# A change to a kernel

A Trainium2 kernel in Tile for eight cores. Each change is traced through the code before it is run; then its result is given, and at the end why.

## The inputs

From the reference program:

~~~python
kernel_name = 'mk_cond_seq_d2_seqx_r4_2fb039'
~~~

The reference program's inputs, by name, type and shape, before any split over the cores:

~~~text
x: bfloat16 [32, 256, 256]
cond_1024: bfloat16 [32, 256]
L0_cond_norm1_w: bfloat16 [256]
L0_cond_film1_w: bfloat16 [256, 512]
L0_cond_film1_b: bfloat16 [512]
L0_cond_q_w: bfloat16 [256, 256]
L0_cond_q_b: bfloat16 [256]
L0_cond_k_w: bfloat16 [256, 256]
L0_cond_k_b: bfloat16 [256]
L0_cond_v_w: bfloat16 [256, 256]
L0_cond_v_b: bfloat16 [256]
L0_cond_proj_w: bfloat16 [256, 256]
L0_cond_proj_b: bfloat16 [256]
L0_cond_norm2_w: bfloat16 [256]
L0_cond_film2_w: bfloat16 [256, 512]
L0_cond_film2_b: bfloat16 [512]
L0_cond_mlp_w1: bfloat16 [256, 1024]
L0_cond_mlp_b1: bfloat16 [1024]
L0_cond_mlp_w2: bfloat16 [1024, 256]
L0_cond_mlp_b2: bfloat16 [256]
L1_cond_w_ada: bfloat16 [256, 1536]
L1_cond_b_ada: bfloat16 [1536]
L1_cond_w_qkv: bfloat16 [256, 768]
L1_cond_w_proj: bfloat16 [256, 256]
L1_cond_b_proj: bfloat16 [256]
L1_cond_w_mlp1: bfloat16 [256, 1024]
L1_cond_b_mlp1: bfloat16 [1024]
L1_cond_w_mlp2: bfloat16 [1024, 256]
L1_cond_b_mlp2: bfloat16 [256]
~~~

## The kernel

This version passes the check below.

~~~python
from contextlib import ExitStack
from concourse import mybir
from concourse.libnrt import PhysicalAddress
from concourse.masks import make_identity
from concourse.replica_groups import get_dma_mask_from_physical, logical_to_physical_core_id
F32 = mybir.dt.float32
BF = mybir.dt.bfloat16
AF = mybir.ActivationFunctionType
ALU = mybir.AluOpType
AX = mybir.AxisListType
POOL = mybir.EngineType.Pool
NOSYNC = mybir.DependencyInfo(mybir.DependencyClass.NoSync, mybir.DependencyReason.DATA)
NB = 4
T = 256
EPS = 1e-6
def input_shard_spec():
    c = ("core_a", "core_b", "hbm")
    return {"x": (c, None, None), "cond_1024": (c, None)}
LAT = {"T": 190, "A": 190, "V": 150, "P": 150, "D": 0}
SAME = {"T": 0, "A": 140, "V": 100, "P": 60}
TABLE_LOAD = 1283
SCARCE = {"T": 1, "A": 1, "V": 1, "P": 0.2}
SLACK = 0.5
class Slot:
    def __init__(self, plan, kind):
        self.plan, self.kind, self.left, self.end, self.bank = plan, kind, 0, 0.0, None
    def f32(self):
        b = self.plan.psum[:, self.bank, :]
        return b
    def pair(self):
        return self.plan.psum[:, self.bank : self.bank + 2, :]
    def bf16(self):
        return self.plan.psum[:, self.bank, :].bitcast(BF)
class Op:
    __slots__ = ("opts", "fn", "deps", "users", "slot", "phase", "bonus", "prio", "lift", "gate", "start", "end", "eng", "first", "idx")
class Plan:
    KINDS = {
        "any": [(b,) for b in (4, 5, 6, 7, 0, 1, 2, 3)],
        "up": [(b,) for b in (0, 1, 2, 3)],
        "one": [(b,) for b in (4, 5, 6, 7)],
        "pair": [(0, 1), (2, 3)],
    }
    def __init__(self, psum):
        self.psum, self.ops, self.writer, self.lift = psum, [], {}, 0
    def slot(self, kind):
        return Slot(self, kind)
    def op(self, opts, fn, r=(), w=(), slot=None, phase=None, gate=None, bonus=0, after=()):
        o = Op()
        o.opts = dict(opts) if not isinstance(opts, tuple) else {opts[0]: opts[1]}
        o.fn, o.slot, o.phase, o.bonus, o.lift, o.gate = fn, slot, phase, bonus, self.lift, gate
        o.deps = []
        for k in r:
            for d in self.writer[k]:
                if d not in o.deps:
                    o.deps.append(d)
        for d in after:
            if d not in o.deps:
                o.deps.append(d)
        for k in w:
            self.writer.setdefault(k, []).append(o)
        o.users, o.start, o.end, o.eng = [], None, None, None
        o.idx = len(self.ops)
        o.first = False
        if slot is not None:
            if not slot.left:
                o.first = True
            slot.left += 1
        for d in o.deps:
            d.users.append(o)
        self.ops.append(o)
        return o
    def load(self, key, t):
        o = self.op(("D", 0), None, w=(key,))
        o.start = o.end = t
        o.eng = "D"
    def order(self):
        phases, gates, work = {}, {}, {}
        for o in self.ops:
            if o.phase is not None:
                phases[o.phase] = phases.get(o.phase, 0) + 1
                work[o.phase] = work.get(o.phase, TABLE_LOAD) + min(o.opts.values())
            if o.gate is not None:
                gates[o.gate] = gates.get(o.gate, 0) + 1
        for o in reversed(self.ops):
            c = min(o.opts.values())
            rest = max([u.prio + LAT[min(o.opts, key=o.opts.get)] for u in o.users], default=0)
            if o.phase is not None:
                rest = max(rest, sum(w for p, w in work.items() if p > o.phase))
            o.prio = c + o.bonus + rest
        holders = [None] * 8
        cur_phase = min(phases)
        free = {"T": 0.0, "A": 0.0, "V": 0.0, "P": 0.0}
        waiting = {o: sum(1 for d in o.deps if d.eng is None) for o in self.ops if o.eng is None}
        ready = [o for o, n in waiting.items() if n == 0]
        for o in self.ops:
            o.prio += o.lift
        done = []
        def slot_time(o):
            best = None
            for banks in self.KINDS[o.slot.kind]:
                t = 0.0
                for b in banks:
                    h = holders[b]
                    if h is not None:
                        if h.left:
                            t = None
                            break
                        t = max(t, h.end)
                if t is not None and (best is None or t < best[0]):
                    best = (t, banks)
            return best
        while ready:
            urgent = max(o.prio for o in ready)
            best_by_eng = {}
            for o in ready:
                if o.phase is not None and o.phase > cur_phase:
                    continue
                if o.gate is not None and any(n for g, n in gates.items() if g < o.gate):
                    continue
                sl = None
                if o.first:
                    sl = slot_time(o)
                    if sl is None:
                        continue
                ways = []
                for e, c in o.opts.items():
                    t = free[e]
                    for d in o.deps:
                        t = max(t, d.end + (LAT[d.eng] if d.eng != e else SAME[e]))
                    if sl:
                        t = max(t, sl[0] + 200)
                    ways.append((t + c, t, e, c))
                limit = min(ways)[0] + SLACK * (urgent - o.prio)
                _, t, e, c = min((x for x in ways if x[0] <= limit), key=lambda x: (SCARCE[x[2]] * x[3], x[0]))
                key = (max(t, free[e] + 40), -o.prio, o.idx)
                if e not in best_by_eng or key < best_by_eng[e][0]:
                    best_by_eng[e] = (key, o, t, c, sl)
            assert best_by_eng, "no operation can start"
            e = min(best_by_eng, key=lambda x: best_by_eng[x][2])
            _, o, t, c, sl = best_by_eng[e]
            o.start, o.end, o.eng = t, t + c, e
            free[e] = o.end
            if o.phase is not None:
                phases[o.phase] -= 1
                if not phases[o.phase]:
                    later = [p for p in phases if p > cur_phase]
                    if o.phase == cur_phase and later:
                        cur_phase = min(later)
                        sw = Op()
                        sw.start, sw.eng, sw.idx, sw.fn = free["A"], "A", o.idx, self.tables[cur_phase]
                        free["A"] += TABLE_LOAD
                        sw.end = free["A"]
                        done.append(sw)
            if o.gate is not None:
                gates[o.gate] -= 1
            if o.slot is not None:
                if o.first:
                    o.slot.bank = sl[1][0]
                    for b in sl[1]:
                        holders[b] = o.slot
                o.slot.left -= 1
                o.slot.end = max(o.slot.end, o.end)
            done.append(o)
            ready.remove(o)
            for u in o.users:
                waiting[u] -= 1
                if not waiting[u]:
                    ready.append(u)
        assert not any(waiting.values()), "operations left over"
        return sorted(done, key=lambda o: (o.start, o.idx))
    def issue(self, keep_warm):
        first = True
        for o in self.order():
            if o.eng == "T" and first:
                keep_warm(int((o.start - 500.0) / 107))
                first = False
            o.fn(o.eng)
            if self.mark is not None and o is self.mark:
                self.at_mark()
def act_cost(n, ptrs=0, sbuf=False):
    return 50 + 0.8333 * n + 93 * ptrs + (43 if sbuf else 0)
COPY32 = {"A": 477, "V": 598}
COPY16 = {"V": 331, "A": 477}
MM = 131
def kernel(tc, ins, outs):
    nc = tc.nc
    out = outs[0]
    with ExitStack() as es:
        cst = es.enter_context(tc.sbuf_pool(name="cst", bufs=1))
        act = es.enter_context(tc.sbuf_pool(name="act", bufs=1))
        wk = es.enter_context(tc.sbuf_pool(name="wk", bufs=4))
        ps = es.enter_context(tc.psum_pool(name="ps", bufs=1))
        psum = ps.tile([128, 8, 512], F32, name="psum")
        pl = Plan(psum)
        ident = cst.tile([128, 128], BF, name="ident")
        make_identity(nc, ident[:])
        xtok = [act.tile([128, 2, 256], BF, name=f"xtok{b}") for b in range(NB)]
        stA = cst.tile([14, 128], BF, name="stA")
        stC = cst.tile([6, 128], BF, name="stC")
        stB = cst.tile([40, 128], BF, name="stB")
        wt = {}
        dma = {"sp": 300.0, "act": 550.0, "pool": 1800.0, "bus": 0.0}
        def arrive(key, q, issue, nbytes):
            dma[q] += issue
            dma["bus"] = max(dma["bus"], dma[q]) + nbytes / 340.0
            pl.load(key, dma["bus"] + 950)
        def load_x(b):
            nc.sync.dma_start(out=xtok[b][:], in_=ins["x"][b].rearrange("(t p) d -> p t d", p=128))
            arrive(f"x{b}", "sp", 720, 131072)
        def load_w(key, rows, cols):
            t = cst.tile([128, rows // 128, cols], BF, name=key)
            nc.sync.dma_start(out=t[:], in_=ins[key][:, :].rearrange("(k p) n -> p k n", p=128))
            arrive(key, "sp", 720, rows * cols * 2)
            wt[key] = t
        def load_v(st, key, row, n, q):
            eng = {"sp": nc.sync, "act": nc.scalar, "pool": nc.gpsimd}[q]
            eng.dma_start(out=st[row : row + n, :], in_=ins[key][:].rearrange("(r c) -> r c", c=128))
            arrive({id(stA): "stA", id(stB): "stB", id(stC): "stC"}[id(st)], q, 720, n * 256)
        load_x(0)
        nc.scalar.dma_start(out=stA[0:8, :], in_=ins["cond_1024"][:, :].rearrange("b (f c) -> (b f) c", c=128))
        arrive("stA", "act", 720, 2048)
        load_v(stA, "L0_cond_film1_b", 10, 4, "act")
        nc.scalar.preload_act_table_set("natural_log_exp_and_others")
        load_w("L0_cond_film1_w", 256, 512)
        load_w("L0_cond_q_w", 256, 256)
        load_v(stA, "L0_cond_norm1_w", 8, 2, "sp")
        load_w("L0_cond_k_w", 256, 256)
        load_x(1)
        load_v(stC, "L0_cond_q_b", 0, 2, "pool")
        load_v(stC, "L0_cond_v_b", 2, 2, "pool")
        load_v(stC, "L0_cond_proj_b", 4, 2, "pool")
        load_x(2)
        load_x(3)
        load_w("L0_cond_v_w", 256, 256)
        load_w("L0_cond_proj_w", 256, 256)
        load_v(stB, "L0_cond_norm2_w", 0, 2, "sp")
        load_v(stB, "L0_cond_film2_b", 2, 4, "sp")
        load_w("L0_cond_film2_w", 256, 512)
        load_v(stB, "L0_cond_mlp_b1", 6, 8, "sp")
        load_v(stB, "L0_cond_mlp_b2", 14, 2, "sp")
        load_v(stB, "L1_cond_b_ada", 16, 12, "sp")
        load_v(stB, "L1_cond_b_proj", 28, 2, "sp")
        load_v(stB, "L1_cond_b_mlp1", 30, 8, "sp")
        load_v(stB, "L1_cond_b_mlp2", 38, 2, "sp")
        load_w("L0_cond_mlp_w1", 256, 1024)
        load_w("L0_cond_mlp_w2", 1024, 256)
        load_w("L1_cond_w_ada", 256, 1536)
        load_w("L1_cond_w_qkv", 256, 768)
        load_w("L1_cond_w_proj", 256, 256)
        load_w("L1_cond_w_mlp1", 256, 1024)
        load_w("L1_cond_w_mlp2", 1024, 256)
        onesm = cst.tile([128, 128], BF, name="onesm")
        nc.vector.memset(onesm[:], 1.0 / 256.0)
        heads = cst.tile([128, 8], F32, name="heads")
        nc.vector.tensor_reduce(heads[:], ident[:].rearrange("p (h c) -> p h c", c=16), axis=AX.X, op=ALU.add)
        epst = cst.tile([128, 1], F32, name="epst")
        nc.vector.memset(epst[:], EPS)
        zero = cst.tile([128, 1], F32, name="zero")
        nc.vector.memset(zero[:], 0.0)
        one = cst.tile([128, 1], F32, name="one")
        nc.vector.memset(one[:], 1.0)
        mhalf = cst.tile([128, 2], F32, name="mhalf")
        nc.vector.memset(mhalf[:], -0.5)
        vts = []
        for b in range(NB):
            vt = act.tile([128, 2, 16, 17], BF, name=f"vt{b}")
            nc.vector.memset(vt[:, :, :, 16:17], 1.0)
            vts.append(vt)
        pes = [act.tile([128, 2, 2, T], BF, name=f"pe{i}") for i in range(8)]
        ms = cst.tile([128, NB, 2], F32, name="ms")
        rs1 = cst.tile([128, NB, 2], F32, name="rs1")
        vecA = cst.tile([128, 14], F32, name="vecA")
        vecC = cst.tile([128, 6], F32, name="vecC")
        condT = cst.tile([128, NB, 2], BF, name="condT")
        vec = cst.tile([128, 40], F32, name="vec")
        qvb = cst.tile([128, 4], BF, name="qvb")
        cbias = cst.tile([128, 4], F32, name="cbias")
        sgm = cst.tile([128, 8], F32, name="sgm")
        siluT = cst.tile([128, NB, 2], BF, name="siluT")
        ada = cst.tile([128, 12, NB], F32, name="ada")
        sh1, sc1, ga1, sh2, sc2, ga2 = (ada[:, 2 * i : 2 * i + 2] for i in range(6))
        gb1 = cst.tile([128, 2, NB], F32, name="gb1")
        gb2 = cst.tile([128, 2, NB], F32, name="gb2")
        st1 = cst.tile([128, 4, NB], F32, name="st1")
        st2 = cst.tile([128, 4, NB], F32, name="st2")
        w2d = {n: cst.tile([128, 2, 256], BF, name=n) for n in ("wqT", "wkT", "wvT", "G", "Wvp")}
        def tiles(name):
            return [act.tile([128, 2, T], BF, name=f"{name}{b}") for b in range(NB)]
        xe, xo, he, ho, kT, qT, ys, zs = (tiles(n) for n in ("xe", "xo", "he", "ho", "kT", "qT", "y", "zt"))
        gs = [act.tile([128, 8, 2, T], BF, name=f"g{i}") for i in range(2)]
        land = [act.tile([128, 7, 2, 256], BF, name=f"land{b}") for b in range(NB)]
        tmp = {}
        def new(name, b, shape=(128, 2, T), dtype=BF):
            t = wk.tile(list(shape), dtype, name=name)
            tmp[name, b] = t
            return t
        def copy(e, o, i):
            if e == "A":
                nc.scalar.activation(o, i, AF.Copy)
            else:
                nc.vector.tensor_copy(o, i)
        def flat(ap):
            return ap.rearrange("p a c -> p (a c)")
        def affine(e, o, i, scale, shift):
            if e == "A":
                nc.scalar.activation(o, i, AF.Identity, bias=shift, scale=scale)
            else:
                (nc.vector if e == "V" else nc.gpsimd).tensor_scalar(o, i, scale, shift, ALU.mult, ALU.add)
        def mm(o, lhsT, rhs, start, stop, **kw):
            nc.tensor.matmul(o, lhsT, rhs, start=start, stop=stop, **kw)
        def linear_fm(s, w, col, h):
            p = s.f32()
            for m in range(2):
                for k in range(2):
                    mm(p[:, m * T : (m + 1) * T], w[:, k, col + m * 128 : col + (m + 1) * 128], h[:, k, :], k == 0, k == 1)
        def linear_tm(s, h, w):
            p = s.f32()
            for t in range(2):
                for k in range(2):
                    mm(p[:, t * 256 : (t + 1) * 256], h[:, k, t * 128 : (t + 1) * 128], w[:, k], k == 0, k == 1)
        def pe_op(cost, fn, r, w, slot=None, **kw):
            return pl.op(("T", cost), lambda e: fn(), r, w, slot, **kw)
        def transpose4(s, src, off=0):
            p = s.bf16()[:, 0:512].rearrange("p (a t) -> p a t", a=2)
            for a in range(2):
                for b in range(2):
                    nc.tensor.transpose(p[:, a, b * 128 : (b + 1) * 128], src[:, b, a * 128 : (a + 1) * 128], ident[:])
        def half16(s):
            return s.bf16()[:, 0:512].rearrange("p (a t) -> p a t", a=2)
        def half32(s):
            return s.f32().rearrange("p (a t) -> p a t", a=2)
        def norm(tag, b, x, xkeys, h, hkey, scale, shift, skeys, center, kind):
            s = pl.slot(kind)
            if center:
                def mean():
                    for k in range(2):
                        mm(s.f32()[:, 0:T], onesm[:], x[:, k, :], k == 0, k == 1)
                pe_op(2 * MM, mean, xkeys, (f"{tag}mean{b}",), s)
                def sub(e):
                    nc.vector.tensor_tensor(
                        new("xc", b)[:], x[:], s.f32()[:, 0:T].unsqueeze(1).broadcast_to([128, 2, T]), ALU.subtract
                    )
                pl.op({"V": 602}, sub, (f"{tag}mean{b}",), (f"{tag}xc{b}",), s)
                src, ck = (lambda: tmp["xc", b]), (f"{tag}xc{b}",)
            else:
                src, ck = (lambda: x), tuple(xkeys)
            def sq(e):
                a, o = src(), new("sq", b)
                if e == "A":
                    nc.scalar.activation(o[:], a[:], AF.Square)
                else:
                    (nc.vector if e == "V" else nc.gpsimd).tensor_tensor(o[:], a[:], a[:], ALU.mult)
            pl.op({"P": 1107, "V": 335, "A": 520}, sq, ck, (f"{tag}sq{b}",))
            def stat():
                for t in range(2):
                    for k in range(2):
                        mm(
                            s.f32()[:, 256 + t : 257 + t], tmp["sq", b][:, k, t * 128 : (t + 1) * 128], onesm[:, 0:1],
                            k == 0, k == 1,
                        )
            pe_op(100, stat, (f"{tag}sq{b}",), (f"{tag}st{b}",), s)
            def var(e):
                nc.vector.tensor_scalar(new("var", b, (128, 2), F32)[:], s.f32()[:, 256:258], EPS, None, ALU.add)
            pl.op({"V": 67}, var, (f"{tag}st{b}",), (f"{tag}var{b}",), s)
            def rstd(e):
                nc.gpsimd.tensor_tensor(new("rstd", b, (128, 2))[:], tmp["var", b][:], mhalf[:], ALU.pow)
            pl.op({"P": 664}, rstd, (f"{tag}var{b}",), (f"{tag}rs{b}",))
            def spread():
                for t in range(2):
                    mm(
                        s.f32()[:, t * 128 : (t + 1) * 128],
                        tmp["rstd", b][:, t : t + 1].broadcast_to([128, 128]), ident[:], True, True,
                    )
            pe_op(132, spread, (f"{tag}rs{b}",) + ck, (f"{tag}bc{b}",), s)
            pl.op(
                {"A": 263, "V": 331}, lambda e: copy(e, new("bc", b, (128, T))[:], s.f32()[:, 0:T]),
                (f"{tag}bc{b}",), (f"{tag}bs{b}",), s,
            )
            def scaled(e):
                (nc.vector if e == "V" else nc.gpsimd).tensor_tensor(
                    new("xn", b)[:], src()[:], tmp["bc", b][:].unsqueeze(1).broadcast_to([128, 2, T]), ALU.mult
                )
            pl.op({"V": 335, "P": 1107}, scaled, (f"{tag}bs{b}",) + ck, (f"{tag}xn{b}",))
            for f in range(2):
                def mod(e, f=f):
                    affine(e, h[:, f, :], tmp["xn", b][:, f, :], scale[:, f, b : b + 1], shift[:, f, b : b + 1])
                pl.op({"P": 527, "V": 256, "A": 492}, mod, (f"{tag}xn{b}",) + skeys, (hkey,))
        def columns(name, st, n, dst):
            s = pl.slot("any")
            pe_op(60, lambda: nc.tensor.transpose(s.bf16()[:, 0:n], st[:], ident[0:n, 0:n]), (name,), (name + "T",), s)
            pl.op({"V": 79}, lambda e: nc.vector.tensor_copy(dst[:], s.bf16()[:, 0:n]), (name + "T",), ("vec" + name,), s)
            return s
        def cond_linear(key, w, src, n, skey):
            s = pl.slot("any")
            def go():
                for m in range(n):
                    for k in range(2):
                        mm(
                            s.f32()[:, m * NB : (m + 1) * NB], w[:, k, m * 128 : (m + 1) * 128], src[:, :, k],
                            k == 0, k == 1,
                        )
            pe_op(50 * n, go, (key, skey), (key + "p",), s)
            return s, lambda: s.f32()[:, 0 : n * NB].rearrange("p (m b) -> p m b", b=NB)
        def film(key, bias, nw, vkey, st, okey):
            s, p = cond_linear(key, wt[key], condT, 4, "condT")
            def go(e):
                nc.vector.tensor_tensor(st[:], p(), bias.unsqueeze(2).broadcast_to([128, 4, NB]), ALU.add)
                nc.vector.scalar_tensor_tensor(
                    st[:, 0:2], st[:, 0:2], 1.0, nw.unsqueeze(2).broadcast_to([128, 2, NB]), ALU.add, ALU.mult
                )
            pl.op({"V": 290}, go, (key + "p", vkey), (okey,), s)
        sA = columns("stA", stA, 14, vecA)
        pl.op(
            {"V": 69}, lambda e: nc.vector.tensor_copy(condT[:].rearrange("p b f -> p (b f)"), sA.bf16()[:, 0:8]),
            ("stAT",), ("condT",), sA,
        )
        film("L0_cond_film1_w", vecA[:, 10:14], vecA[:, 8:10], "vecstA", st1, "st1")
        def transposed(key, name):
            s = pl.slot("any")
            pe_op(264, lambda: transpose4(s, wt[key]), (key,), (name + "p",), s)
            pl.op(COPY16, lambda e: copy(e, w2d[name][:], half16(s)), (name + "p",), (name,), s)
        def merged(a, akey, c, ckey, name, scale):
            s = pl.slot("any")
            def go():
                for i in range(2):
                    for m in range(2):
                        mm(s.f32()[:, i * 256 : (i + 1) * 256], a[:, m, i * 128 : (i + 1) * 128], c[:, m, :], m == 0, m == 1)
            pe_op(4 * MM, go, (akey, ckey), (name + "p",), s)
            def out_(e):
                if e == "A":
                    nc.scalar.activation(flat(w2d[name][:]), s.f32(), AF.Copy, scale=scale)
                else:
                    nc.vector.tensor_scalar(flat(w2d[name][:]), s.f32(), scale, None, ALU.mult)
            pl.op(COPY32, out_, (name + "p",), (name,), s)
        transposed("L0_cond_q_w", "wqT")
        transposed("L0_cond_k_w", "wkT")
        merged(w2d["wqT"], "wqT", w2d["wkT"], "wkT", "G", 1.0 / 16.0)
        transposed("L0_cond_v_w", "wvT")
        merged(w2d["wvT"], "wvT", wt["L0_cond_proj_w"], "L0_cond_proj_w", "Wvp", 1.0)
        columns("stB", stB, 40, vec)
        columns("stC", stC, 6, vecC)
        pl.op({"V": 69}, lambda e: nc.vector.tensor_copy(qvb[:], vecC[:, 0:4]), ("vecstC",), ("qvb",))
        scb = pl.slot("any")
        def cb_mm():
            for j, w in ((0, w2d["wkT"]), (2, wt["L0_cond_proj_w"])):
                for i in range(2):
                    for m in range(2):
                        mm(
                            scb.f32()[:, j + i : j + i + 1], w[:, m, i * 128 : (i + 1) * 128], qvb[:, j + m : j + m + 1],
                            m == 0, m == 1,
                        )
        pe_op(210, cb_mm, ("qvb", "wkT", "L0_cond_proj_w"), ("cbp",), scb)
        def cb_out(e):
            nc.vector.tensor_scalar(cbias[:, 0:2], scb.f32()[:, 0:2], 1.0 / 16.0, None, ALU.mult)
            nc.vector.tensor_tensor(cbias[:, 2:4], scb.f32()[:, 2:4], vecC[:, 4:6], ALU.add)
        pl.op({"V": 150}, cb_out, ("cbp", "vecstC"), ("cbias",), scb)
        film("L0_cond_film2_w", vec[:, 2:6], vec[:, 0:2], "vecstB", st2, "st2")
        pl.op({"V": 70}, lambda e: nc.vector.tensor_scalar(sgm[:], vecA[:, 0:8], -1.0, 80.0, ALU.mult, ALU.min), ("vecstA",), ("sg0",))
        pl.op({"A": 100}, lambda e: nc.scalar.activation(sgm[:], sgm[:], AF.Exp), ("sg0",), ("sg1",), phase=0)
        def silu(e):
            nc.vector.tensor_scalar(sgm[:], sgm[:], 1.0, None, ALU.add)
            nc.vector.reciprocal(sgm[:], sgm[:])
            nc.vector.tensor_tensor(siluT[:].rearrange("p b f -> p (b f)"), sgm[:], vecA[:, 0:8], ALU.mult)
        pl.op({"V": 525}, silu, ("sg1", "vecstA"), ("silu",))
        s_ada, p_ada = cond_linear("L1_cond_w_ada", wt["L1_cond_w_ada"], siluT, 12, "silu")
        def ada_out(e):
            nc.vector.tensor_tensor(ada[:], p_ada(), vec[:, 16:28].unsqueeze(2).broadcast_to([128, 12, NB]), ALU.add)
            for s in (sc1, sc2):
                nc.vector.tensor_scalar(s, s, 1.0, None, ALU.add)
            for g, o, c in ((ga1, gb1, 28), (ga2, gb2, 38)):
                nc.vector.tensor_tensor(o[:], g, vec[:, c : c + 2].unsqueeze(2).broadcast_to([128, 2, NB]), ALU.mult)
        pl.op({"V": 500}, ada_out, ("L1_cond_w_adap", "vecstB"), ("ada",), s_ada)
        def l0(b, phase, kind):
            for t in range(2):
                pl.op(
                    {"A": 400},
                    lambda e, t=t: nc.scalar.activation(
                        new("junk", (b, t), (128, 256))[:], xtok[b][:, t, :], AF.Square, accum_out=ms[:, b, t : t + 1]
                    ),
                    (f"x{b}",), (f"ms{b}",),
                )
            def rs1_out(e):
                lg = new("lg", b, (128, 2), F32)
                nc.scalar.activation(lg[:], ms[:, b], AF.Ln, bias=epst[:], scale=1.0 / 256.0)
                nc.scalar.activation(rs1[:, b], lg[:], AF.Exp, scale=-0.5)
            pl.op({"A": 425}, rs1_out, (f"ms{b}",), (f"rs1{b}",), phase=0)
            for t in range(2):
                def xnorm(e, t=t):
                    if t == 0:
                        new("xn1", b)
                    (nc.vector if e == "V" else nc.gpsimd).tensor_scalar(
                        tmp["xn1", b][:, t, :], xtok[b][:, t, :], rs1[:, b, t : t + 1], zero[:], ALU.mult, ALU.add
                    )
                pl.op(
                    {"V": 256, "P": 527}, xnorm, (f"x{b}", f"rs1{b}") + ((f"xn1{b}0",) if t else ()), (f"xn1{b}{t}", f"xn1{b}")
                )
            s = pl.slot(kind)
            pe_op(264, lambda: transpose4(s, tmp["xn1", b]), (f"xn1{b}",), (f"xnT{b}",), s)
            for f in range(2):
                pl.op(
                    {"V": 319, "A": 449},
                    lambda e, f=f: affine(
                        e, he[b][:, f, :], half16(s)[:, f, :], st1[:, f, b : b + 1], st1[:, 2 + f, b : b + 1]
                    ),
                    (f"xnT{b}", "st1"), (f"h1{b}",), s,
                )
            su = pl.slot(kind)
            pe_op(4 * MM, lambda: linear_fm(su, w2d["G"], 0, he[b]), (f"h1{b}", "G"), (f"up{b}",), su)
            def u_out(e):
                u = new("u", b)
                if e == "V":
                    nc.vector.tensor_tensor(u[:], half32(su), cbias[:, 0:2].unsqueeze(2).broadcast_to([128, 2, T]), ALU.add)
                else:
                    for f in range(2):
                        nc.scalar.activation(u[:, f, :], half32(su)[:, f, :], AF.Identity, bias=cbias[:, f : f + 1])
            pl.op({"V": 602, "A": 712}, u_out, (f"up{b}", "cbias"), (f"u{b}",), su)
            sv = pl.slot(kind)
            pe_op(4 * MM, lambda: linear_tm(sv, he[b], w2d["Wvp"]), (f"h1{b}", "Wvp"), (f"vp{b}",), sv)
            pl.op(COPY32, lambda e: copy(e, flat(new("v", b)[:]), sv.f32()), (f"vp{b}",), (f"v{b}",), sv)
            sl = pl.slot(kind)
            sp = pl.slot(kind)
            mx, sm = (cst.tile([128, 2], F32, name=f"{n}{b}") for n in ("mx", "sm"))
            for q in range(2):
                def logits(q=q):
                    for k in range(2):
                        mm(
                            sl.f32()[:, q * T : (q + 1) * T], tmp["u", b][:, k, q * 128 : (q + 1) * 128], he[b][:, k, :],
                            k == 0, k == 1,
                        )
                pe_op(2 * MM, logits, (f"u{b}", f"h1{b}"), (f"s{b}{q}",), sl)
                def top(e, q=q):
                    nc.vector.tensor_reduce(mx[:, q : q + 1], half32(sl)[:, q, :], axis=AX.X, op=ALU.max, negate=True)
                pl.op({"V": 331}, top, (f"s{b}{q}",), (f"mx{b}{q}",), sl)
                def probs(e, q=q):
                    if q == 0:
                        new("pr", b)
                    nc.scalar.activation(
                        tmp["pr", b][:, q, :], half32(sl)[:, q, :], AF.Exp, bias=mx[:, q : q + 1],
                        accum_out=sm[:, q : q + 1],
                    )
                pl.op(
                    {"A": 450}, probs, (f"mx{b}{q}",) + ((f"e{b}0",) if q else ()), (f"e{b}{q}",), sl, phase=phase
                )
                pl.op(
                    {"V": 70}, lambda e, q=q: nc.vector.reciprocal(sm[:, q : q + 1], sm[:, q : q + 1]),
                    (f"e{b}{q}",), (f"r{b}{q}",),
                )
                def normalize(e, q=q):
                    (nc.vector if e == "V" else nc.gpsimd).tensor_scalar(
                        tmp["pr", b][:, q, :], tmp["pr", b][:, q, :], sm[:, q : q + 1], zero[:], ALU.mult, ALU.add
                    )
                pl.op({"V": 256, "P": 527}, normalize, (f"r{b}{q}",), (f"pr{b}{q}",))
                def turn(q=q):
                    for k in range(2):
                        nc.tensor.transpose(
                            half16(sp)[:, k, q * 128 : (q + 1) * 128], tmp["pr", b][:, q, k * 128 : (k + 1) * 128], ident[:]
                        )
                pe_op(132, turn, (f"pr{b}{q}",) + ((f"pt{b}0",) if q else ()), (f"pt{b}{q}",), sp)
            pl.op(COPY16, lambda e: copy(e, new("pT", b)[:], half16(sp)), (f"pt{b}0", f"pt{b}1"), (f"pT{b}",), sp)
            so = pl.slot(kind)
            def x_in():
                for f in range(2):
                    for t in range(2):
                        mm(
                            half32(so)[:, f, t * 128 : (t + 1) * 128], xtok[b][:, t, f * 128 : (f + 1) * 128], ident[:],
                            f == 0 and t == 0, False, skip_group_check=True,
                        )
            xin = pe_op(264, x_in, (f"x{b}", f"pt{b}0"), (f"xi{b}",), so)
            def pv():
                for f in range(2):
                    for k in range(2):
                        mm(
                            half32(so)[:, f, :], tmp["v", b][:, k, f * 128 : (f + 1) * 128], tmp["pT", b][:, k, :],
                            False, f == 1 and k == 1, skip_group_check=True,
                        )
            pe_op(4 * MM, pv, (f"v{b}", f"pT{b}", f"xi{b}"), (f"o{b}",), so)
            for f in range(2):
                def x1_out(e, f=f):
                    bias = cbias[:, 2 + f : 3 + f]
                    if e == "A":
                        nc.scalar.activation(xo[b][:, f, :], half32(so)[:, f, :], AF.Identity, bias=bias)
                    else:
                        nc.vector.tensor_scalar(xo[b][:, f, :], half32(so)[:, f, :], bias, None, ALU.add)
                pl.op({"A": 356, "V": 392}, x1_out, (f"o{b}", "cbias"), (f"x1{b}",), so)
            norm("n", b, xo[b], (f"x1{b}",), ho[b], f"h2{b}", st2[:, 0:2], st2[:, 2:4], ("st2",), False, kind)
        def mlp(tag, bs, h, hkey, w1key, w2key, brow, func, phase):
            w1, w2, nb = wt[w1key], wt[w2key], len(bs)
            accs = [pl.slot("one") for _ in bs]
            prev = [()] * nb
            per = 2 // nb
            for j in range(8 // per):
                s = pl.slot("up")
                def up(j=j, s=s):
                    for i in range(per):
                        m = per * j + i
                        for x, b in enumerate(bs):
                            for k in range(2):
                                mm(
                                    s.f32()[:, (i + x) * T : (i + x + 1) * T], w1[:, k, m * 128 : (m + 1) * 128],
                                    h[b][:, k, :], k == 0, k == 1,
                                )
                pe_op(4 * MM, up, tuple(f"{hkey}{b}" for b in bs) + (w1key,), (f"{tag}u{bs[0]}{j}",), s, gate=phase)
                for i in range(per):
                    m = per * j + i
                    def gelu(e, i=i, m=m, s=s):
                        o = gs[bs[0] // 2][:, m, bs[0] % 2 : bs[0] % 2 + nb, :].rearrange("p b t -> p (b t)")
                        nc.scalar.activation(
                            o, s.f32()[:, i * T : (i + nb) * T], func, bias=vec[:, brow + m : brow + m + 1]
                        )
                    pl.op(
                        {"A": act_cost(nb * T, 1)}, gelu, (f"{tag}u{bs[0]}{j}", "vecstB"), (f"{tag}g{bs[0]}{j}",), s,
                        phase=phase,
                    )
                for x, b in enumerate(bs):
                    if (j + 1) * per % 2:
                        continue
                    ks = ((j + 1) * per - 2, (j + 1) * per - 1)
                    def down(ks=ks, x=x, b=b):
                        for k in ks:
                            for f in range(2):
                                mm(
                                    accs[x].f32()[:, f * T : (f + 1) * T], w2[:, k, f * 128 : (f + 1) * 128],
                                    gs[b // 2][:, k, b % 2, :], k == 0 and f == 0, k == 7 and f == 1, skip_group_check=True,
                                )
                    keys = tuple(f"{tag}g{bs[0]}{k // per}" for k in ks)
                    prev[x] = (pe_op(4 * MM, down, keys + (w2key,), (f"{tag}d{b}{ks[0]}",), accs[x], after=prev[x]),)
            return [(b, accs[x], f"{tag}d{b}6") for x, b in enumerate(bs)]
        def mlp0(bs, phase):
            for b, acc, key in mlp("a", bs, ho, "h2", "L0_cond_mlp_w1", "L0_cond_mlp_w2", 6, AF.Gelu, phase):
                for f in range(2):
                    pl.op(
                        {"V": 396},
                        lambda e, f=f, b=b, acc=acc: nc.vector.scalar_tensor_tensor(
                            xe[b][:, f, :], half32(acc)[:, f, :], vec[:, 14 + f : 15 + f], xo[b][:, f, :], ALU.add, ALU.add
                        ),
                        (key, f"x1{b}"), (f"x2{b}",), acc,
                    )
        wq = wt["L1_cond_w_qkv"]
        def pre(b):
            norm("p", b, xe[b], (f"x2{b}",), he[b], f"h3{b}", sc1, sh1, ("ada",), True, "one")
            sk = pl.slot("one")
            pe_op(4 * MM, lambda: linear_fm(sk, wq, 0, he[b]), (f"h3{b}", "L1_cond_w_qkv"), (f"kp{b}",), sk)
            pl.op(COPY32, lambda e: copy(e, flat(kT[b][:]), sk.f32()), (f"kp{b}",), (f"kT{b}",), sk)
            sq = pl.slot("one")
            pe_op(4 * MM, lambda: linear_fm(sq, wq, 256, he[b]), (f"h3{b}", "L1_cond_w_qkv"), (f"qp{b}",), sq)
            def q_out(e):
                if e == "A":
                    nc.scalar.activation(flat(qT[b][:]), sq.f32(), AF.Copy, scale=1.0 / 16.0)
                else:
                    nc.vector.tensor_scalar(flat(qT[b][:]), sq.f32(), 1.0 / 16.0, None, ALU.mult)
            pl.op(COPY32, q_out, (f"qp{b}",), (f"qT{b}",), sq)
            sv = pl.slot("one")
            pe_op(4 * MM, lambda: linear_tm(sv, he[b], wq[:, :, 512:768]), (f"h3{b}", "L1_cond_w_qkv"), (f"wp{b}",), sv)
            pl.op(
                COPY32,
                lambda e: copy(e, vts[b][:, :, :, 0:16], sv.f32().rearrange("p (t h c) -> p t h c", t=2, c=16)),
                (f"wp{b}",), (f"vt{b}",), sv,
            )
        pv_ops, score_ops = [], []
        def attn(b, phase):
            for f in range(2):
                sy = pl.slot("one")
                first = ()
                def yv(sy=sy):
                    return sy.f32()[:, 0:272].rearrange("p (q h c) -> p q h c", q=2, c=17)
                for st in range(4):
                    n = (b * 2 + f) * 4 + st
                    s = pl.slot("pair")
                    for i in range(2):
                        def mask(e, i=i, st=st, f=f):
                            t = wk.tile([128, T], BF, name="km", bufs=24)
                            tmp["km", b, f, 2 * st + i] = t
                            h = 2 * st + i
                            (nc.vector if e == "V" else nc.gpsimd).tensor_scalar(
                                t[:], kT[b][:, f, :], heads[:, h : h + 1], zero[:], ALU.mult, ALU.add
                            )
                        pl.op(
                            {"P": 527, "V": 256}, mask, (f"kT{b}",), (f"km{n}",),
                            after=(score_ops[n - 10],) if n >= 10 else (),
                        )
                    def scores(s=s, st=st, f=f):
                        for i in range(2):
                            for k in range(2):
                                mm(
                                    s.pair()[:, i, k * T : (k + 1) * T],
                                    tmp["km", b, f, 2 * st + i][:, k * 128 : (k + 1) * 128], qT[b][:, f, :], True, True,
                                )
                    score_ops.append(pe_op(4 * MM, scores, (f"km{n}", f"qT{b}"), (f"sp{n}",), s, gate=phase))
                    pl.op(
                        {"A": 904},
                        lambda e, s=s, n=n: nc.scalar.activation(
                            pes[n % 8][:].rearrange("p i k t -> p i (k t)"), s.pair(), AF.Exp
                        ),
                        (f"sp{n}",), (f"pe{n}",), s, phase=phase, after=(pv_ops[n - 8],) if n >= 8 else (),
                    )
                    def mix(st=st, n=n, yv=yv, f=f):
                        for i in range(2):
                            hl = 2 * st + i
                            for q in range(2):
                                for k in range(2):
                                    mm(
                                        yv()[:, q, hl, :], pes[n % 8][:, i, k, q * 128 : (q + 1) * 128],
                                        vts[b][:, k, 8 * f + hl, :], k == 0, k == 1,
                                    )
                    o = pe_op(210, mix, (f"pe{n}", f"vt{b}"), (f"y{b}{f}",), sy, after=first)
                    first = first or (o,)
                    pv_ops.append(o)
                def y_out(e, yv=yv, f=f):
                    rc = new("rc", (b, f), (128, 2, 8), F32)
                    nc.vector.reciprocal(rc[:], yv()[:, :, :, 16])
                    nc.vector.tensor_tensor(
                        ys[b][:, :, f * 128 : (f + 1) * 128].rearrange("p q (h c) -> p q h c", c=16), yv()[:, :, :, 0:16],
                        rc[:].unsqueeze(3).broadcast_to([128, 2, 8, 16]), ALU.mult,
                    )
                pl.op({"V": 500}, y_out, (f"y{b}{f}",), (f"yn{b}{f}",), sy)
        def gated(tag, b, s, key, x, xkey, gate, gb, o, okey):
            for f in range(2):
                def base(e, f=f):
                    if e == "V":
                        nc.vector.tensor_scalar(o[:, f, :], x[:, f, :], gb[:, f, b : b + 1], None, ALU.add)
                    else:
                        nc.gpsimd.tensor_scalar(o[:, f, :], x[:, f, :], one[:], gb[:, f, b : b + 1], ALU.mult, ALU.add)
                pl.op({"P": 527, "V": 196}, base, (xkey, "ada"), (f"{tag}xb{b}{f}",))
                pl.op(
                    {"V": 396},
                    lambda e, f=f: nc.vector.scalar_tensor_tensor(
                        o[:, f, :], half32(s)[:, f, :], gate[:, f, b : b + 1], o[:, f, :], ALU.mult, ALU.add
                    ),
                    (key, f"{tag}xb{b}{f}"), (okey,), s,
                )
        def post(b):
            so = pl.slot("one")
            prev = ()
            for f in range(2):
                s = pl.slot("one")
                def tr(f=f, s=s):
                    for q in range(2):
                        nc.tensor.transpose(
                            s.bf16()[:, q * 128 : (q + 1) * 128], ys[b][:, q, f * 128 : (f + 1) * 128], ident[:]
                        )
                pe_op(132, tr, (f"yn{b}{f}",), (f"yp{b}{f}",), s)
                pl.op(
                    {"V": 198, "A": 263}, lambda e, f=f, s=s: copy(e, new("yT", (b, f), (128, T))[:], s.bf16()[:, 0:T]),
                    (f"yp{b}{f}",), (f"yT{b}{f}",), s,
                )
                def proj(f=f):
                    for m in range(2):
                        mm(
                            so.f32()[:, m * T : (m + 1) * T], wt["L1_cond_w_proj"][:, f, m * 128 : (m + 1) * 128],
                            tmp["yT", (b, f)][:], f == 0 and m == 0, f == 1 and m == 1, skip_group_check=True,
                        )
                prev = (pe_op(2 * MM, proj, (f"yT{b}{f}", "L1_cond_w_proj"), (f"pj{b}{f}",), so, after=prev),)
            gated("c", b, so, f"pj{b}1", xe[b], f"x2{b}", ga1, gb1, xo[b], f"x3{b}")
            norm("q", b, xo[b], (f"x3{b}",), ho[b], f"h4{b}", sc2, sh2, ("ada",), True, "one")
        def mlp1(bs, phase):
            for b, acc, key in mlp("b", bs, ho, "h4", "L1_cond_w_mlp1", "L1_cond_w_mlp2", 30, AF.Gelu_apprx_tanh, phase):
                gated("z", b, acc, key, xo[b], f"x3{b}", ga2, gb2, xe[b], f"z{b}")
                s = pl.slot("one")
                pe_op(264, lambda b=b, s=s: transpose4(s, xe[b]), (f"z{b}",), (f"zp{b}",), s)
                pl.op(COPY16, lambda e, b=b, s=s: copy(e, zs[b][:], half16(s)), (f"zp{b}",), (f"zs{b}",), s, bonus=8500 if b > 1 else 0)
        odst = out[:, :, :].rearrange("(r b) (t p) d -> b p r t d", b=NB, p=128)
        def send(bs):
            for arm in tc.SwitchCoreId([POOL, mybir.EngineType.SP], n=128):
                rank = arm.logical % 8
                node = arm.node_id_4
                dst = logical_to_physical_core_id(arm.logical - rank, node)
                if rank:
                    to = PhysicalAddress.from_phys(dst, node_id=node)
                    mask = get_dma_mask_from_physical(arm.pa.phys, dst)
                    for b in bs:
                        cc.remote_dma(
                            land[b][:, rank - 1], zs[b][:], remote_sem=cc.sems[b], pid=to.pnc, routing_id=to.rid,
                            dma_engine_mask=mask,
                        )
                else:
                    total = 0
                    for r in range(1, 8):
                        src = logical_to_physical_core_id(arm.logical + r, node)
                        total += bin(get_dma_mask_from_physical(src, dst)).count("1")
                    if 0 in bs:
                        cc.wait_entry_barrier(synchronizes=[l[:] for l in land])
                    for b in bs:
                        nc.sync.dma_start(out=odst[b][:, 0], in_=zs[b][:])
                        cc.wait_inc(cc.sems[b], total, acquire=[land[b][:]])
                        for t in range(2):
                            nc.sync.dma_start(out=odst[b][:, 1:8, t], in_=land[b][:, :, t])
        for b in range(NB):
            l0(b, 0, "any")
        mlp0((0, 1), 1)
        mlp0((2, 3), 1)
        for b in range(NB):
            pre(b)
            attn(b, 2)
            post(b)
        mlp1((0, 1), 3)
        flag = cst.tile([1, 1], mybir.dt.int32, name="flag")
        nc.vector.memset(flag[:], 0)
        def at_mark():
            reg = nc.values_load(flag[0:1, 0:1], engines=(mybir.EngineType.PE, mybir.EngineType.Activation, mybir.EngineType.DVE, POOL, mybir.EngineType.SP), min_val=0, max_val=100000)
            with tc.If(reg > 0, preferred_fallthrough_block=False):
                nc.vector.tensor_copy(zs[0][:], xe[0][:])
                nc.scalar.activation(zs[1][:], xe[1][:], AF.Copy)
                nc.tensor.matmul(psum[:, 7, 384:512], onesm[:], onesm[:], start=True, stop=True)
        pl.at_mark = at_mark
        pl.mark = pl.writer["zs1"][0]
        pl.op({"P": 4000}, lambda e: send((0, 1)), ("zs0", "zs1"), ("send",), bonus=8000)
        mlp1((2,), 3)
        mlp1((3,), 3)
        pl.tables = [
            lambda e, n=n: nc.scalar.preload_act_table_set(n)
            for n in (None, "gelu_and_others", "exp_and_others", "gelu_apprx_tanh_and_others")
        ]
        with tc.collective(replica_groups=[list(range(8))], sems=NB, shared_outs=[l[:] for l in land]) as cc:
            with tc.manual_schedule():
                def keep_warm(n):
                    for _ in range(n):
                        mm(psum[:, 7, 384:512], onesm[:], onesm[:], True, True)
                pl.issue(keep_warm)
                send((2, 3))
~~~

## The check

Each version is built for the chip and then run in the instruction-level simulator with its race detector on. The run must end, and the outputs must be finite and agree with the reference within bounds. A version can fail by a data race, a semaphore race, a deadlock, NaN or inf, wrong values, a read of memory that it has not written, or a refusal by the build. The simulator fills memory that was never written with NaN and refuses most reads of bytes that still belong to an earlier tile. Tile gives a tile its slot at its first write; tiles of one tag take their slots in the order in which the code first writes them, while other ready work may be reordered; a deadlock over slots is found when the kernel is built.

## Change 1, to the kernel above

~~~diff
--- before.py
+++ after.py
@@ -42,6 +42,7 @@
     }
     def __init__(self, psum):
         self.psum, self.ops, self.writer, self.lift = psum, [], {}, 0
+        self.mark = None
     def slot(self, kind):
         return Slot(self, kind)
     def op(self, opts, fn, r=(), w=(), slot=None, phase=None, gate=None, bonus=0, after=()):
@@ -175,7 +176,7 @@
                 keep_warm(int((o.start - 500.0) / 107))
                 first = False
             o.fn(o.eng)
-            if self.mark is not None and o is self.mark:
+            if o is self.mark:
                 self.at_mark()
 def act_cost(n, ptrs=0, sbuf=False):
     return 50 + 0.8333 * n + 93 * ptrs + (43 if sbuf else 0)
@@ -189,6 +190,7 @@
         cst = es.enter_context(tc.sbuf_pool(name="cst", bufs=1))
         act = es.enter_context(tc.sbuf_pool(name="act", bufs=1))
         wk = es.enter_context(tc.sbuf_pool(name="wk", bufs=4))
+        wk2 = es.enter_context(tc.sbuf_pool(name="wk2", bufs=1))
         ps = es.enter_context(tc.psum_pool(name="ps", bufs=1))
         psum = ps.tile([128, 8, 512], F32, name="psum")
         pl = Plan(psum)
@@ -287,6 +289,15 @@
         def tiles(name):
             return [act.tile([128, 2, T], BF, name=f"{name}{b}") for b in range(NB)]
         xe, xo, he, ho, kT, qT, ys, zs = (tiles(n) for n in ("xe", "xo", "he", "ho", "kT", "qT", "y", "zt"))
+        zf = tiles("zf")
+        recip = cst.tile([128, NB, 2, 2, 8], F32, name="recip")
+        clip = cst.tile([128, 128], F32, name="clip")
+        count = cst.tile([128, 1], BF, name="count")
+        onec = cst.tile([128, 1], BF, name="onec")
+        nc.vector.memset(onec[:], 1.0)
+        bad = cst.tile([1, 1], mybir.dt.int32, name="bad")
+        safe = [cst.tile([128, n], d, name=k) for k, n, d in (("skm", T, BF), ("sp", T, BF), ("spT", T, BF), ("smx", 1, F32), ("ssm", 1, F32))]
+        safe[2] = safe[2][:].rearrange("p (k t) -> p k t", k=2)
         gs = [act.tile([128, 8, 2, T], BF, name=f"g{i}") for i in range(2)]
         land = [act.tile([128, 7, 2, 256], BF, name=f"land{b}") for b in range(NB)]
         tmp = {}
@@ -706,11 +717,11 @@
                     first = first or (o,)
                     pv_ops.append(o)
                 def y_out(e, yv=yv, f=f):
-                    rc = new("rc", (b, f), (128, 2, 8), F32)
-                    nc.vector.reciprocal(rc[:], yv()[:, :, :, 16])
+                    rc = recip[:, b, f]
+                    nc.vector.reciprocal(rc, yv()[:, :, :, 16])
                     nc.vector.tensor_tensor(
                         ys[b][:, :, f * 128 : (f + 1) * 128].rearrange("p q (h c) -> p q h c", c=16), yv()[:, :, :, 0:16],
-                        rc[:].unsqueeze(3).broadcast_to([128, 2, 8, 16]), ALU.mult,
+                        rc.unsqueeze(3).broadcast_to([128, 2, 8, 16]), ALU.mult,
                     )
                 pl.op({"V": 500}, y_out, (f"y{b}{f}",), (f"yn{b}{f}",), sy)
         def gated(tag, b, s, key, x, xkey, gate, gb, o, okey):
@@ -754,10 +765,56 @@
             norm("q", b, xo[b], (f"x3{b}",), ho[b], f"h4{b}", sc2, sh2, ("ada",), True, "one")
         def mlp1(bs, phase):
             for b, acc, key in mlp("b", bs, ho, "h4", "L1_cond_w_mlp1", "L1_cond_w_mlp2", 30, AF.Gelu_apprx_tanh, phase):
-                gated("z", b, acc, key, xo[b], f"x3{b}", ga2, gb2, xe[b], f"z{b}")
+                gated("z", b, acc, key, xo[b], f"x3{b}", ga2, gb2, zf[b], f"z{b}")
                 s = pl.slot("one")
-                pe_op(264, lambda b=b, s=s: transpose4(s, xe[b]), (f"z{b}",), (f"zp{b}",), s)
+                pe_op(264, lambda b=b, s=s: transpose4(s, zf[b]), (f"z{b}",), (f"zp{b}",), s)
                 pl.op(COPY16, lambda e, b=b, s=s: copy(e, zs[b][:], half16(s)), (f"zp{b}",), (f"zs{b}",), s, bonus=8500 if b > 1 else 0)
+        def check():
+            r = recip[:].rearrange("p b f q h -> p (b f q h)")
+            def outside(e):
+                nc.vector.tensor_scalar(clip[:], r, 1e-30, 1e30, ALU.max, ALU.min)
+                nc.vector.tensor_tensor(clip[:], clip[:], r, ALU.not_equal)
+                nc.vector.tensor_reduce(count[:], clip[:], axis=AX.X, op=ALU.max)
+            pl.op({"V": 700}, outside, tuple(f"yn{b}{f}" for b in range(NB) for f in range(2)), ("count",))
+            s = pl.slot("one")
+            pe_op(50, lambda: mm(s.f32()[0:1, 0:1], count[:], onec[:], True, True), ("count",), ("badp",), s)
+            pl.op({"V": 70}, lambda e: nc.vector.tensor_copy(bad[:], s.f32()[0:1, 0:1]), ("badp",), ("bad",), s)
+        def safe_attn(b):
+            km, p, pT, mx, sm = safe
+            for f in range(2):
+                for hl in range(8):
+                    nc.gpsimd.tensor_scalar(km[:], kT[b][:, f, :], heads[:, hl : hl + 1], zero[:], ALU.mult, ALU.add)
+                    for q in range(2):
+                        sl = psum[:, 2 * q, 0:T]
+                        mm(sl, qT[b][:, f, q * 128 : (q + 1) * 128], km[:], True, True)
+                        nc.vector.tensor_reduce(mx[:], sl, axis=AX.X, op=ALU.max, negate=True)
+                        nc.scalar.activation(p[:], sl, AF.Exp, bias=mx[:], accum_out=sm[:])
+                        nc.vector.reciprocal(sm[:], sm[:])
+                        nc.vector.tensor_scalar(p[:], p[:], sm[:], None, ALU.mult)
+                        turned = psum[:, 2 * q + 1, 0:128].bitcast(BF).rearrange("p (k t) -> p k t", k=2)
+                        for k in range(2):
+                            nc.tensor.transpose(turned[:, k, :], p[:, k * 128 : (k + 1) * 128], ident[:])
+                        nc.vector.tensor_copy(pT, turned)
+                        y = psum[:, 4 + q, 0:16]
+                        for k in range(2):
+                            mm(y, pT[:, k, :], vts[b][:, k, 8 * f + hl, 0:16], k == 0, k == 1)
+                        c = f * 128 + hl * 16
+                        nc.vector.tensor_copy(ys[b][:, q, c : c + 16], y)
+        def safe_l1(bs):
+            nonlocal pl, wk
+            fast, fast_wk = pl, wk
+            nc.scalar.preload_act_table_set("exp_and_others")
+            for b in bs:
+                safe_attn(b)
+            nc.scalar.preload_act_table_set("gelu_apprx_tanh_and_others")
+            for b in bs:
+                pl, wk = Plan(psum), wk2
+                for key in (f"x2{b}", f"yn{b}0", f"yn{b}1", "ada", "vecstB") + tuple(k for k in wt if k.startswith("L1")):
+                    pl.load(key, 0.0)
+                post(b)
+                mlp1((b,), 3)
+                pl.issue(lambda n: None)
+            pl, wk = fast, fast_wk
         odst = out[:, :, :].rearrange("(r b) (t p) d -> b p r t d", b=NB, p=128)
         def send(bs):
             for arm in tc.SwitchCoreId([POOL, mybir.EngineType.SP], n=128):
@@ -792,17 +849,15 @@
             pre(b)
             attn(b, 2)
             post(b)
+        check()
         mlp1((0, 1), 3)
-        flag = cst.tile([1, 1], mybir.dt.int32, name="flag")
-        nc.vector.memset(flag[:], 0)
+        rv = []
         def at_mark():
-            reg = nc.values_load(flag[0:1, 0:1], engines=(mybir.EngineType.PE, mybir.EngineType.Activation, mybir.EngineType.DVE, POOL, mybir.EngineType.SP), min_val=0, max_val=100000)
-            with tc.If(reg > 0, preferred_fallthrough_block=False):
-                nc.vector.tensor_copy(zs[0][:], xe[0][:])
-                nc.scalar.activation(zs[1][:], xe[1][:], AF.Copy)
-                nc.tensor.matmul(psum[:, 7, 384:512], onesm[:], onesm[:], start=True, stop=True)
-        pl.at_mark = at_mark
-        pl.mark = pl.writer["zs1"][0]
+            engines = [getattr(mybir.EngineType, n) for n in ("PE", "Activation", "DVE", "Pool", "SP")]
+            rv.append(nc.values_load(bad[0:1, 0:1], engines=engines, min_val=0, max_val=128))
+            with tc.If(rv[0] > 0, preferred_fallthrough_block=False):
+                safe_l1((0, 1))
+        pl.at_mark, pl.mark = at_mark, pl.writer["zs1"][0]
         pl.op({"P": 4000}, lambda e: send((0, 1)), ("zs0", "zs1"), ("send",), bonus=8000)
         mlp1((2,), 3)
         mlp1((3,), 3)
@@ -816,4 +871,6 @@
                     for _ in range(n):
                         mm(psum[:, 7, 384:512], onesm[:], onesm[:], True, True)
                 pl.issue(keep_warm)
+                with tc.If(rv[0] > 0, preferred_fallthrough_block=False):
+                    safe_l1((2, 3))
                 send((2, 3))
~~~

### Trace

**Step 1, the diff in order.**
- `Plan.__init__` gains `self.mark = None`, and `issue` tests `o is self.mark`.
- New pool `wk2`, bufs=1.
- New tiles: `zf` (4 × [128,2,256] BF), `recip`, `clip`, `count`, `onec` (memset 1.0), `bad` (int32) and five `safe` buffers.
- `y_out` writes its reciprocals to `recip[:, b, f]` instead of a `wk` tile.
- `mlp1` puts z in `zf[b]` instead of `xe[b]`.
- New `check()`, using one PSUM slot of kind "one".
- New `safe_attn` (banks 0 to 5) and `safe_l1` (nested Plan, `wk2`).
- The probe with `flag` becomes a load of `bad` and an `If`. A second `If` precedes `send((2, 3))`.

**Step 2, mark and nested Plan state.** Does the nested Plan lack an attribute that `issue` uses? `mark` is now None and every `o` is an Op, so `at_mark` is not re-entered. `self.tables` is touched only if `later` is non-empty. The nested Plan has phase 3 alone, so `later` is empty. Gates are all 3, and nothing is lower. The outer `pl.mark` is set after `mlp1((0, 1), 3)`, when the "zs1" writer exists.

**Step 3, keys of the nested Plan.** `post(b)` reads `yn{b}0`, `yn{b}1`, `L1_cond_w_proj`, `x2{b}` and "ada". `mlp1` reads `h4{b}` and `x3{b}` (written inside), both L1 mlp weights and "vecstB". The load tuple covers these, the weights through `k.startswith("L1")`. `nonlocal pl, wk` rebinds the kernel's variables. `new` therefore takes from `wk2`, and both names are restored before outer issuing continues. For b=1, `gs[0][:, m, 1:2]` stays in bounds.

**Step 4, recip and the check arithmetic.** `recip` is [128,4,2,2,8], so `recip[:, b, f]` is [128,2,8] and matches `yv()[:, :, :, 16]`. The eight y_out trips write all 128 columns. `outside` waits on all eight `yn` keys, so no column is unwritten. Clipping to 1e-30 and 1e30 leaves ordinary reciprocals bit-identical, and not_equal gives 0. The max reduction puts 0 or 1 in bf16 exactly and sums nothing. The matmul has K=128, M=1, N=1 with both operands bf16, and `onec` was set at the start. The result 0 is copied to int32 `bad`. VectorE may read PSUM, and each of these ops has at most one PSUM input.

**Step 5, is `bad` written before `values_load`?** No edge joins it to the mark; list order decides. The last `yn31` is followed by about 700 + 190 + 50 + 190 + 70 = 1200 ns of check work. The phase 3 gelus start only after the last phase 2 exp, then take a table load of 1283 and eight gelus of about 570. After them come down, gated (396), a transpose (264) and the copy, roughly 7 µs in all. VectorE also serves `post(3)` there but has gaps, since the scheduler ranks by start time. The exact list cannot be formed by hand. The margin of several microseconds makes `bad` earlier, and Tile orders the load after that write.

**Step 6, the check's slot.** Banks 4 to 7 are shared with mlp accumulators. Two go to batches 0 and 1, and the single-batch accumulators start later. `slot_time` returns None only while all four are held, and the check is ready early. The assert is not reached on this reading.

**Step 7, yT with one buffer.** `post` writes two yT tiles. Nested schedule:
- tr0 starts at 200 and ends at 332.
- tr1 runs 332 to 464.
- copy0 starts at 522 and ends at 720 on VectorE.
- copy1 starts at 654 (ScalarE) or 720 (VectorE).
- proj0 starts at 720 + 190 = 910.

So copy1 is issued before proj0 reads the first tile, while `wk2` has one slot for the name. Is this a cycle? copy1 needs proj0 done, and proj0 needs only copy0 and its weights. On TensorE the order is tr0, tr1, proj0, none of which needs copy1. What stands ahead of copy0 on its engine does not need copy1 either. Per-engine queues therefore drain. Only a `manual_schedule` that allots slots strictly in one global order would find a deadlock here. That behaviour is not printed, so this remains a real risk and not a shown failure.

**Step 8, the other `wk2` tags.** xc, sq, var, rstd, bc and xn are written once per nested plan. All their readers are issued before the next b, so one buffer suffices.

**Step 9, operands of `safe_attn`.** GpSimd reads `kT` and `heads` and writes `km`, all SBUF. The logits take 256 fp32 columns of bank 0 or 2. `turned` is 128 fp32 columns bitcast to 256 bf16, in bank 1 or 3. Transposes write bf16 in even runs. `y` is 16 columns of bank 4 or 5. `sm` and `mx` are fp32 [128,1]. Nothing here is illegal.

**Step 10, does the If clobber live PSUM?** The first If sits mid-schedule, while accumulators of batches 2 and 3 may be partial; the body uses those banks. If taken, it would overwrite them. With `bad` = 0 the body is skipped. The drawn inputs already give finite, agreeing outputs with unshifted exp, so sums beyond 1e30 are not expected. Dependencies from the skipped body only add waits.

**Step 11, zf replacing xe.** `base` writes both halves of `zf[b]` before stt reads them (key `zxb`), and `transpose4` waits on `z{b}`. `xe` keeps x2 for the slow path. `tmp` entries for b 0 and 1 overwritten in the If have no later outer reader, because zs1 depends on those norms and the batch 0 norm precedes the shared mlp.

**Step 12, second If.** `rv[0]` was filled during `pl.issue`. The body touches zs[2] and zs[3], ys, xo and zf. The in-flight send reads zs[0] and zs[1] and the landing tiles. No overlap.

**Step 13, space.** Per partition, weights total about 34.8 KB, the 32 activation tiles 32.8 KB, land 28.7 KB, `wk` 47 KB, pes and gs 32.8 KB, and the rest about 17 KB, near 193 KB. Growth is about 11 KB (zf 4096, `wk2` about 4200, safe about 1600, recip and clip 1024). That gives about 204 KB against about 212,800 bytes, more than 5 KiB below the limit.

**Step 14, weighing.** The executed path gains the check, a changed z buffer and a second skipped branch, each closed above. The riskiest new access is copy1's write to the single yT slot ahead of proj0. It is closed by proj0's dependence on `yT{b}0` and the weights alone, provided slots are waited for per engine. A build deadlock there ranks first among failures, with `bad` read too early second. The forecast is a pass, with moderate confidence.

Verdict before the run: it passes the check (chance of passing: 60 in 100).

### Result

The version read memory that it had not written, or went out of bounds.

~~~text
concourse.bass_interp.WorkerFailure: Worker process crashed during simulation: 1 (exit code 1), 2 (exit code 1), 3 (exit code 1), 4 (exit code 1), 5 (exit code 1), 6 (exit code 1), 7 (exit code 1), 8 (exit code 1)
Worker 1 raised RuntimeError: Attempt to read data for sbuf tensor bad_256 (id: 105) accessed memory that's uninitialized
(The other workers' errors are in this exception's `raised`, and on stderr.)
~~~

## Trying a fix

The message says that `bad` (`bad_256`) was read while unwritten; its only reader is `values_load` in `at_mark`, issued after "zs1". No edge joins "bad" to "zs1". By `order`, the check's matmul has priority 50 + 190 + 70 = 310, while "zs1" inherits over 12000 from `send`. TensorE ties go to priority, and `mlp1((0, 1), 3)` alone queues eight ups and eight downs of 524, about 8.4 µs, more than its gelus take; Step 5 left that out. The check likely starves there, so its copy is issued after the load that `at_mark` introduces. A repair must place "bad" before the mark; an initial memset would only hide a stale decision. "zs0" has the same missing edge: issued late, it would overwrite the safe result. Nested plans lack both keys, hence `get`.

~~~diff
--- before.py
+++ after.py
@@ -769,5 +769,9 @@
                 s = pl.slot("one")
                 pe_op(264, lambda b=b, s=s: transpose4(s, zf[b]), (f"z{b}",), (f"zp{b}",), s)
-                pl.op(COPY16, lambda e, b=b, s=s: copy(e, zs[b][:], half16(s)), (f"zp{b}",), (f"zs{b}",), s, bonus=8500 if b > 1 else 0)
+                pl.op(
+                    COPY16, lambda e, b=b, s=s: copy(e, zs[b][:], half16(s)), (f"zp{b}",), (f"zs{b}",), s,
+                    bonus=8500 if b > 1 else 0,
+                    after=pl.writer.get("bad", []) + pl.writer.get("zs0", []) if b == 1 else (),
+                )
         def check():
             r = recip[:].rearrange("p b f q h -> p (b f q h)")
~~~

The mark now starts after both "bad" and "zs0" end, so the sorted list issues their writes first and Tile can order the load. The check chain also inherits the priority of "zs1". The transpose slot of batch 1 may wait longer, but the other three banks of kind "one" are released by work that does not need it, so no cycle forms. Space is unchanged. A fault in a skipped branch or a new schedule's tile order could still show. Chance of passing: 80 in 100.

The patched version passed the check.

The pass confirms that ordering `bad` before the mark removes the uninitialised read; the patched version was not run on a chip. It cures the fault. The "zs1" copy now also waits for the check, giving up that overlap. A separate mark op reading "bad", "zs0" and "zs1" would order the load too, but "send" would then have to wait for that op, since it now waits only for "zs0" and "zs1". The "zs0" edge was not tested alone, and the starvation stays likely. "Nested plans lack both keys" is too wide: batch 0's plan writes "zs0".

## Why change 1 failed

The deciding rule comes from the code: `Plan` orders ops only through keys, `after`, slots, phases and gates, and a read emitted by a hook has none of these of its own. It inherits only what its anchor waits for. Before the change, the hook read `flag`, which a memset wrote before any issuing, so its place in the list did not matter.

A chip would be harmed too (not run): leftover bytes would decide both branches, and a leftover 0 would skip the safe path even where the check finds a bad column.

The trace in hindsight. Step 5 saw that "no edge joins it to the mark; list order decides", then closed the question with "The margin of several microseconds makes `bad` earlier". Its first 190 should be `LAT["V"]` = 150, so the sum is 1160, not 1200. It also said "the scheduler ranks by start time", but the key is `(max(t, free[e] + 40), -o.prio, o.idx)`: among ops that can start by then, priority decides.

Step 6 called the slot safe because the assert would not fire, without asking how late the matmul could get a bank. Step 14's "each closed above" rests on these two steps and falls with them. The missing edge was visible before any run.

Step 12's "filled during `pl.issue`" did not ask with what. Step 10 took `bad` = 0 for granted. Step 7 put proj0 at 910; after a copy on VectorE, `LAT` gives 720 + 150 = 870. Its yT deadlock is no fault here: the patched version keeps those lines. Step 13 put `wk` at 47 KB; counted by name, xc, sq, xn, xn1, u, v, pr and pT take 4096 bytes each over four buffers, junk, bc and yT 2048 each and km 12,288, so it is about 51.5 KB. The total is then nearer 208 KB than 204, still under the limit.

To carry over. When a hook emits a read outside a hand-written scheduler's dependency keys, look for an edge, direct or through other ops, from the writer to the hook's anchor, or for a write issued before the list, as `flag` had. An estimated time margin replaces neither, least of all for a writer with no users and hence low priority.
